# A change to a kernel

A Trainium2 kernel in raw Bass. Each change is traced through the code before it is run; then its result is given, and at the end why.

## The inputs

From the reference program:

~~~python
kernel_name = 'mk_seq_postln_d1_jaxref_r8_70a0e4'
~~~

The reference program's inputs, by name, type and shape:

~~~text
L0_attn_states: float32 [8, 256, 128]
L0_attn_Wq: float32 [128, 1024]
L0_attn_bq: float32 [1024]
L0_attn_Wk: float32 [128, 1024]
L0_attn_bk: float32 [1024]
L0_attn_Wv: float32 [128, 1024]
L0_attn_bv: float32 [1024]
L0_attn_Wo: float32 [1024, 128]
L0_attn_bo: float32 [128]
L0_ffn_centroids: float32 [8, 128]
L0_ffn_ln_g: float32 [8, 128]
L0_ffn_ln_b: float32 [8, 128]
L0_ffn_w1: float32 [8, 512, 128]
L0_ffn_b1: float32 [8, 512]
L0_ffn_w2: float32 [8, 128, 512]
L0_ffn_b2: float32 [8, 128]
~~~

## The kernel

This version passes the check below. Parts that the changes do not touch are left out, as marked.

~~~python
from contextlib import ExitStack
import concourse.bass as bass
from concourse import mybir
from concourse.alu_op_type import AluOpType as ALU
ACT = mybir.ActivationFunctionType
AX = mybir.AxisListType
F32 = mybir.dt.float32
F32R = mybir.dt.float32r
BF16 = mybir.dt.bfloat16
I32 = mybir.dt.int32
U32 = mybir.dt.uint32
P = 128
EPS = 1e-5
BLOCK_TILES = 4
# ... lines 15 to 27 stand in the diff
            plan.append(("ctxT", i))
        if i == 1:
            plan += [("v", u) for u in range(4)]
        if 2 <= i <= 5:
# ... lines 32 to 38 stand in the diff
def attention_moe(nc, x, Wq, bq, Wk, bk, Wv, bv, Wo, bo, cen, ln_g, ln_b, w1, b1, w2, b2, out):
    B, S, D = x.shape
    HD = Wq.shape[1]
    E, F, _ = w1.shape
    N = B * S
    DH = 64
    C = HD // P
    BLOCKS = N // BLOCK
    FK = F // P
    TILES = N // P + E
    DV = DH + 1
    WBC = F + FK + 2
    SLOTS = E * N + PAD_TILES * P
    assert (S, D, DH * 2, C, BLOCK) == (2 * P, P, P, 8, 2 * S) and TILES % LOADS == 0
# ... lines 53 to 55 left out
    with ExitStack() as ctx:
        def sb(name, shape, dt=F32):
            return ctx.enter_context(nc.sbuf_tensor(name, shape, dt))
        def sem(name):
            return ctx.enter_context(nc.semaphore(name))
        ps_scores = ctx.enter_context(nc.psum_tensor("ps_scores", [P, 4, 512], F32))
        ps_ctx = ctx.enter_context(nc.psum_tensor("ps_ctx", [P, 2, 512], F32))
        ps_work = ctx.enter_context(nc.psum_tensor("ps_work", [P, 2, 512], F32))
        ident = sb("ident", [P, P])
        seen_keys = sb("seen_keys", [P, P])
        before = sb("before", [P, P], BF16)
# ... lines 67 to 74 left out
        small_rows = sb("small_rows", [P, P])
        small = sb("small", [P, P])
        bv_parts = sb("bv_parts", [64, HD], F32R)
        b2_all = sb("b2_all", [P, E, D])
        x_in = sb("x_in", [P, BLOCK_TILES, D])
# ... lines 80 to 82 left out
        w_hi = [sb(f"w_hi{n}", [P, HD], F32R) for n in range(4)]
        w_lo = [sb(f"w_lo{n}", [P, HD], F32R) for n in range(4)]
        qT = sb("qT", [P, 2, BLOCK])
        kT = sb("kT", [P, 2, BLOCK])
# ... lines 87 to 92 left out
        aT = sb("aT", [P, BLOCK])
        bv_row = probs[0:1, 0, 0:HD]
        y = sb("y", [P, BLOCK_TILES, D])
        stats = sb("stats", [P, BLOCK_TILES, 6])
        mv = sb("mv", [P, BLOCK_TILES, 2])
        var_eps = sb("var_eps", [P, BLOCK_TILES, 1])
        minus_half = sb("minus_half", [P, BLOCK_TILES, 1])
        rstd = sb("rstd", [P, BLOCK_TILES, 1])
        pay = sb("pay", [P, BLOCK_TILES, ROW])
        x1T = sb("x1T", [P, BLOCK])
        cenT = sb("cenT", [P, E])
# ... lines 104 to 110 left out
        seen = sb("seen", [P, BLOCK_TILES + 1, E], BF16)
# ... lines 112 to 116 left out
        w1n = sb("w1n", [P, E * FK, D])
        w2n = sb("w2n", [P, E, F])
        wb = sb("wb", [P, E * WBC])
        w2T = sb("w2T", [P, E * F])
        stage = wb[:, 0:4 * HD]
# ... lines 122 to 126 left out
        past = sb("past", [P, TILES, E])
        past_t = sb("past_t", [P, TILES, E])
        exp_of = sb("exp_of", [P, TILES])
        skipped = sb("skipped", [P, TILES])
# ... lines 131 to 157 stand in the diff
        small_ready = sem("small_ready")
        slots_filled = sem("slots_filled")
        wproj_split = sem("wproj_split")
# ... lines 161 to 165 left out
        exp_done = sem("exp_done")
        probs_ready = sem("probs_ready")
        ctx_ready = sem("ctx_ready")
        ctx_normed = sem("ctx_normed")
# ... lines 170 to 178 stand in the diff
        top_ready = sem("top_ready")
        expneg_ready = sem("expneg_ready")
        chosen_ready = sem("chosen_ready")
        slot_ready = sem("slot_ready")
        scatter_begun = sem("scatter_begun")
        scattered = sem("scattered")
        turned = sem("turned")
# ... lines 186 to 192 stand in the diff
        hin_ready = sem("hin_ready")
        h_filled = sem("h_filled")
        hT_ready = sem("hT_ready")
# ... lines 196 to 198 left out
        stored = [sem(f"stored{n}") for n in range(LOADS)]
        first_plan, steady_plan = work_plan(True), work_plan(False)
        assert len(first_plan) % 2 == 0 and len(steady_plan) % 2 == 0
        def work(s, kind, i=0):
            if isinstance(s, str):
                plan, base = TAIL_PLAN, (len(first_plan) + (BLOCKS - 1) * len(steady_plan)) // 2
            elif isinstance(s, int) and s == 0:
                plan, base = first_plan, 0
            else:
                plan, base = steady_plan, (s - 1) * (len(steady_plan) // 2) + len(first_plan) // 2
            k = plan.index((kind, i))
            return k % 2, base + (k // 2 + 1)
        def wait(eng, s, value):
            if isinstance(value, int) and value <= 0:
                return
            eng.wait_ge(s, value)
        BQ, BK, BO, B1, LG, LB, CEN = 0, C, 2 * C, 2 * C + 1, 2 * C + 1 + E * FK, 2 * C + 1 + E * FK + E, 2 * C + 1 + E * FK + 2 * E
        SMALL = CEN + E
        N_SMALL = 7
        block = ctx.enter_context(nc.Block())
        @block.sync
        def _(sp):
            def x_tiles(s):
# ... lines 222 to 230 stand in the diff
            sp.dma_start(b2_all[:].rearrange("p e d -> p (e d)"),
                         b2.rearrange("e d -> (e d)").partition_broadcast(P)).then_inc(wffn_loaded, 16)
            sp.wait_ge(consts_ready, 1)
# ... lines 234 to 236 left out
            for n in range(4):
                sp.dma_start(view[:, n * per:(n + 1) * per, :],
                             fill[:].unsqueeze(1).broadcast_to([P, per, ROW])).then_inc(slots_filled, 16)
            def body(s):
                b, n = work(s - 1, "xT")
                sp.wait_ge(work_drained[b], n)
                sp.dma_start(x_in[:], x_tiles(s)).then_inc(x_loaded, 16)
                wait(sp, y_ready, s - 1)
                sp.dma_start(x_res[:], x_tiles(s - 1)).then_inc(xres_loaded, 16)
            body(1)
            with sp.Fori(2, BLOCKS) as s:
                body(s)
            sp.wait_ge(y_ready, BLOCKS - 1)
# ... lines 250 to 260 stand in the diff
            def link(ins):
# ... lines 262 to 280 stand in the diff
            link(pool.memset(seen_keys[:], 1.0))
            link(pool.affine_select(out=seen_keys[:], in_=seen_keys[:], compare_op=ALU.is_ge, fill=0.0, base=0,
                                    pattern=[[1, P]], channel_multiplier=-1))
# ... lines 284 to 286 left out
            pool.iota(tile_ids[:], pattern=[[1, TILES]], base=0, channel_multiplier=0, allow_small_or_imprecise_dtypes=True)
# ... lines 288 to 291 left out
            link(pool.memset(vals[:, :, :, DH:DV], 1.0))
            link(pool.memset(pay[:], 0.0))
            link(pool.memset(minus_half[:], -0.5))
            link(pool.memset(eps[:], EPS))
# ... lines 296 to 315 stand in the diff
                for t in range(BLOCK_TILES):
                    pool.indirect_dma_start(slots, bass.IndirectOffsetOnAxis(ap=slot_i[:, t:t + 1], axis=0),
                                            pay[:, t, :], None, bounds_check=SLOTS - 1,
                                            oob_is_err=False).then_inc(scattered, 16)
            def body(s, first=False):
                for i in range(8):
# ... lines 322 to 328 stand in the diff
            pool.wait_ge(slots_filled, 64)
# ... lines 330 to 352 stand in the diff
        def _(act):
            def tanh_qk(s, i):
                par = i % 2
                for kind, dst, base in (("q", qT, BQ), ("k", kT, BK)):
                    b, n = work(s, kind, i)
                    act.wait_ge(work_filled[b], n)
                    act.activation(dst[:, par, :], ps_work[:, b, :], ACT.Tanh,
                                   bias=small[:, base + i:base + i + 1]).then_inc(work_drained[b], 1)
            def tanh_v(s, u):
# ... lines 362 to 364 left out
                act.activation(vals[:, t, half * C:(half + 1) * C, 0:DH],
                               ps_work[:, b, :].rearrange("p (h d) -> p h d", d=DH), ACT.Tanh).then_inc(work_drained[b], 1)
            def exp_scores(g, par):
                act.wait_ge(scores_ready, g + 1)
                ps = ps_scores[:].rearrange("p (h z) c -> p h z c", h=2)
                act.activation(probs[:, par, 0:2 * BLOCK].rearrange("p (h c) -> p h c", h=2), ps[:, :, 0, :],
                               ACT.Exp, scale=DH ** -0.5).then_inc(exp_done, 1)
                act.activation(probs[:, par, 2 * BLOCK:3 * BLOCK].rearrange("p (h c) -> p h c", h=2),
                               ps[:, :, 1, 0:S], ACT.Exp, scale=DH ** -0.5).then_inc(exp_done, 1)
            def tanh_out(s):
                b, n = work(s, "proj")
                act.wait_ge(work_filled[b], n)
                act.activation(aT[:], ps_work[:, b, :], ACT.Tanh, bias=small[:, BO:BO + 1]).then_inc(work_drained[b], 1)
            def copy_x1T(s):
                b, n = work(s, "x1T")
                act.wait_ge(work_filled[b], n)
                act.copy(x1T[:], ps_work[:, b, :]).then_inc(work_drained[b], 1)
            def exp_gate(blk):
                act.wait_ge(top_ready, blk + 1)
                act.activation(exp_neg[:], top[:, :, 0:1], ACT.Exp, scale=-1.0).then_inc(expneg_ready, 1)
            def body(s, first=False):
# ... lines 386 to 391 stand in the diff
                        for u in range(4):
                            tanh_v(s, u)
                    if 2 <= i <= 5:
                        tanh_v(s, i + 2)
                    if i == 5 and not first:
# ... lines 397 to 403 stand in the diff
            body(0, True)
            with act.Fori(1, BLOCKS) as s:
                body(s)
            exp_scores(8 * BLOCKS - 1, 1)
            wbv = wb[:].rearrange("p (e c) -> p e c", e=E)
            def drain_turned(n):
                act.wait_ge(turned, n + 1)
                dst = wbv[:, n, 0:F] if n < E else w2T[:, (n - E) * F:(n - E + 1) * F]
                act.copy(dst, ps_scores[:, n % 4, :]).then_inc(turn_drained, 1)
# ... lines 413 to 420 left out
            exp_gate(BLOCKS - 1)
            def relu(j):
# ... lines 423 to 443 stand in the diff
            def link(ins):
# ... lines 445 to 462 stand in the diff
                link(dve.tensor_copy(xT_hi[:], ps_work[:, b, :]))
                dve.tensor_tensor(xT_lo[:], ps_work[:, b, :], xT_hi[:], ALU.subtract).then_inc(work_drained[b], 1)
            def normalise(g, par):
                dve.wait_ge(ctx_ready, g + 1)
                c = ps_ctx[:, :, 0:BLOCK_TILES * DV].rearrange("p h (t e) -> p h t e", e=DV)
                link(dve.reciprocal(rden[:], c[:, :, :, DH:DV]))
                dve.tensor_tensor(ctxn[:, par].rearrange("p t h d -> p h t d"), c[:, :, :, 0:DH],
                                  rden[:].broadcast_to([P, 2, BLOCK_TILES, DH]), ALU.mult).then_inc(ctx_normed, 1)
            def split_cT(s, i, c):
                b, n = work(s, "ctxT", i)
                dve.wait_ge(work_filled[b], n)
                link(dve.tensor_copy(cT_hi[:, c, :], ps_work[:, b, :]))
                dve.tensor_tensor(cT_lo[:, c, :], ps_work[:, b, :], cT_hi[:, c, :], ALU.subtract).then_inc(work_drained[b], 1)
            def layer_norm_1(s, blk):
                b, n = work(s, "attn")
                dve.wait_ge(work_filled[b], n)
                dve.wait_ge(xres_loaded, 16 * (blk + 1))
                dve.tensor_tensor(y[:].rearrange("p t d -> p (t d)"), ps_work[:, b, :],
                                  x_res[:].rearrange("p t d -> p (t d)"), ALU.add).then_inc(work_drained[b], 1)
                dve.wait_ge(work_drained[b], n)
                for t in range(BLOCK_TILES):
                    last = dve.bn_stats(stats[:, t, :], y[:, t, :])
                link(last)
                dve.sem_inc(y_ready, 1)
                for t in range(BLOCK_TILES):
# ... lines 488 to 499 stand in the diff
                dve.tensor_copy(aff[:].rearrange("p t e -> p (t e)"),
                                ps_work[:, b, 0:BLOCK_TILES * E]).then_inc(work_drained[b], 1)
                dve.wait_ge(work_drained[b], n)
                for t in range(BLOCK_TILES):
                    last = dve.max(top[:, t, :], aff[:, t, :])
                last.then_inc(top_ready, 1)
                dve.wait_ge(top_ready, blk + 1)
                for t in range(BLOCK_TILES):
                    last = dve.max_index(top_at[:, t, :], top[:, t, :], aff[:, t, :])
                link(last)
                link(dve.tensor_copy(top_f[:], top_at[:, :, 0:1]))
                dve.tensor_copy(seen[:, 0, :], seen[:, BLOCK_TILES, :])
                link(dve.tensor_tensor(chosen[:], expert_ids[:].unsqueeze(1).broadcast_to([P, BLOCK_TILES, E]),
                                       top_f[:].broadcast_to([P, BLOCK_TILES, E]), ALU.is_equal))
                for t in range(BLOCK_TILES):
                    link(dve.tensor_tensor(seen[:, t + 1, :], seen[:, t, :], chosen[:, t, :], ALU.add))
                dve.sem_inc(chosen_ready, 1)
            def place(s, blk):
                b, n = work(s, "rank")
                dve.wait_ge(expneg_ready, blk + 1)
                link(dve.tensor_scalar(exp_one[:], exp_neg[:], 1.0, None, ALU.add))
                dve.reciprocal(pay[:, :, ALPHA:ALPHA + 1], exp_one[:])
                dve.tensor_copy(pay[:].bitcast(I32)[:, :, TOKEN:TOKEN + 1], token_f[:])
                dve.wait_ge(work_filled[b], n)
                dve.tensor_tensor(slot8[:], ps_work[:, b, 0:BLOCK_TILES * E].rearrange("p (t e) -> p t e", e=E),
                                  region[:].unsqueeze(1).broadcast_to([P, BLOCK_TILES, E]),
                                  ALU.add).then_inc(work_drained[b], 1)
                dve.wait_ge(work_drained[b], n)
                link(dve.tensor_tensor(slot8c[:], slot8[:], chosen[:], ALU.mult))
                link(dve.tensor_reduce(slot_f[:], slot8c[:], AX.X, ALU.add))
                dve.tensor_scalar(token_f[:], token_f[:], float(BLOCK), None, ALU.add)
                dve.tensor_copy(slot_i[:].unsqueeze(2), slot_f[:]).then_inc(slot_ready, 1)
            def body(s, first=False):
# ... lines 533 to 538 stand in the diff
                        split_cT(s, i, (i + 5) % 8)
# ... lines 540 to 545 stand in the diff
                            place(s, s - 1)
            body(0, True)
            for s in range(1, BLOCKS):
                body(s)
            normalise(8 * BLOCKS - 2, 0)
            split_cT("tail", 0, C - 3)
            normalise(8 * BLOCKS - 1, 1)
            split_cT("tail", 1, C - 2)
            split_cT("tail", 2, C - 1)
            wbv = wb[:].rearrange("p (e c) -> p e c", e=E)
            dve.tensor_copy(wbv[:, :, F:F + FK], small[:, B1:B1 + E * FK].rearrange("p (e k) -> p e k", e=E))
# ... lines 557 to 562 stand in the diff
            dve.wait_ge(work_filled[b], n)
            link(dve.tensor_copy(n_e[:], ps_work[:, b, 0:E]))
            link(dve.tensor_tensor(over[:], n_e[:].unsqueeze(2).broadcast_to([P, E, 16]),
                                   thresholds[:].unsqueeze(1).broadcast_to([P, E, 16]), ALU.is_gt))
            link(dve.tensor_reduce(tiles_e[:].unsqueeze(2), over[:], AX.X, ALU.add))
            link(dve.tensor_tensor(ends8[:], upto[:], tiles_e[:].unsqueeze(1).broadcast_to([P, E, E]), ALU.mult))
            link(dve.tensor_reduce(ends[:].unsqueeze(2), ends8[:], AX.X, ALU.add))
            link(dve.tensor_tensor(past[:], tile_ids[:].unsqueeze(2).broadcast_to([P, TILES, E]),
                                   ends[:].unsqueeze(1).broadcast_to([P, TILES, E]), ALU.is_ge))
            dve.tensor_reduce(exp_of[:].unsqueeze(2), past[:], AX.X, ALU.add)
            link(dve.tensor_tensor(past_t[:], past[:], tiles_e[:].unsqueeze(1).broadcast_to([P, TILES, E]), ALU.mult))
            link(dve.tensor_reduce(skipped[:].unsqueeze(2), past_t[:], AX.X, ALU.add))
            link(dve.tensor_tensor(row_of[:], tile_ids[:], skipped[:], ALU.subtract))
            link(dve.tensor_scalar(row_of2[:], row_of[:], float(P), None, ALU.mult))
            dve.tensor_scalar(table[:, 0, :], exp_of[:], float(E - 1), None, ALU.min)
            link(dve.scalar_tensor_tensor(out=table[:, 1, :], in0=exp_of[:], scalar=float(N), in1=row_of2[:],
# ... lines 579 to 623 stand in the diff
                b, n = work(s, kind, i)
                wait(pe, work_drained[b], n - 1)
                return b
            def transposes(b, tiles):
                for t in range(BLOCK_TILES):
                    last = pe.transpose(ps_work[:, b, t * P:(t + 1) * P], tiles[t], ident[:])
                last.then_inc(work_filled[b], 1)
# ... lines 631 to 634 left out
            def turn_x(s):
                pe.wait_ge(x_loaded, 16 * (s + 1))
                b = fill_work(s, "xT")
                transposes(b, [x_in[:, t, :] for t in range(BLOCK_TILES)])
            def drained(s, kind, i=0):
# ... lines 640 to 646 stand in the diff
                    cols = slice(i * P, (i + 1) * P)
# ... lines 648 to 653 stand in the diff
                pe.matmul(ps_work[:, b, :], ones_rows[:], bv_parts[:, cols], start=True, stop=False)
                product3(ps_work[:, b, :], (xT_hi[:, toks], xT_lo[:, toks]), (w_hi[2][:, cols], w_lo[2][:, cols]),
                         start=False).then_inc(work_filled[b], 1)
            def scores(g, par, s, i):
                if isinstance(s, str):
                    for kind in "qk":
                        b, n = work(BLOCKS - 1, kind, 7)
                        pe.wait_ge(work_drained[b], n)
                elif i:
                    drained(s, "q", i - 1)
                    drained(s, "k", i - 1)
# ... lines 665 to 678 stand in the diff
            def drained_before(s):
                for kind in "qk":
# ... lines 681 to 683 left out
            def contexts(g, par, pair):
                pe.wait_ge(probs_ready, 2 * (g + 1))
                wait(pe, ctx_normed, g)
                for hh in range(2):
                    h = 2 * pair + hh
                    first = probs[:, par, hh * BLOCK:(hh + 1) * BLOCK]
                    second = probs[:, par, 2 * BLOCK + hh * S:2 * BLOCK + (hh + 1) * S]
                    for bb in range(2):
# ... lines 692 to 695 left out
                        last = pe.matmul(o1, second[:, bb * P:(bb + 1) * P], vals[:, t1, h, :],
                                         start=False, stop=True)
                last.then_inc(ctx_ready, 1)
# ... lines 699 to 702 left out
            def project_out(s):
# ... lines 704 to 708 left out
                for c in range(C):
                    cols = slice(c * P, (c + 1) * P)
                    last = product3(ps_work[:, b, :], (w_hi[3][:, cols], w_lo[3][:, cols]),
                                    (cT_hi[:, c, :], cT_lo[:, c, :]), start=(c == 0), stop=(c == C - 1))
                last.then_inc(work_filled[b], 1)
# ... lines 714 to 717 left out
            def turn_x1(s, blk):
                pe.wait_ge(x1_ready, blk + 1)
                b = fill_work(s, "x1T")
                transposes(b, [pay[:, t, 0:D] for t in range(BLOCK_TILES)])
            def affinities(s):
                drained(s, "x1T")
                b = fill_work(s, "aff")
                for t in range(BLOCK_TILES):
                    last = pe.matmul(ps_work[:, b, t * E:(t + 1) * E], x1T[:, t * P:(t + 1) * P], cenT[:],
                                     start=True, stop=True)
                last.then_inc(work_filled[b], 1)
            def ranks(s, blk):
                pe.wait_ge(chosen_ready, blk + 1)
                b = fill_work(s, "rank")
                o = ps_work[:, b, 0:BLOCK_TILES * E]
                pe.matmul(o, before[:], chosen[:].rearrange("p t e -> p (t e)"), start=True, stop=False)
                pe.matmul(o, ones[:], seen[:, 0:BLOCK_TILES, :].rearrange("p t e -> p (t e)"), start=False,
                          stop=True).then_inc(work_filled[b], 1)
            def body(s, first=False):
                for i in range(8):
                    if i == 0:
# ... lines 739 to 744 stand in the diff
                            drained(s, "v", 2)
                        if i == 6:
                            drained(s, "v", 7)
                            drained(s, "v", 6)
                        contexts(8 * s - 2 + i, i % 2, (i - 2) % 8)
                    if i == 3 and not first:
                        project_out(s)
                    if i >= 3 or not first:
                        turn_ctx(s, i, 8 * s - 3 + i, (i + 1) % 2)
                    if i == 1:
                        for u in range(4):
                            project_v(s, u)
                    if 2 <= i <= 5:
                        project_v(s, i + 2)
                    if not first:
                        if i == 4:
                            turn_attn(s)
                        if i == 5:
                            turn_x1(s, s - 1)
                        if i == 6:
# ... lines 765 to 778 stand in the diff
                pe.wait_ge(exp_done, 16 * BLOCKS)
                if n >= 4:
                    pe.wait_ge(turn_drained, n - 3)
                for k in range(FK):
                    src = w1n[:, n * FK + k, :] if n < E else w2n[:, n - E, k * P:(k + 1) * P]
                    last = pe.transpose(ps_scores[:, n % 4, k * P:(k + 1) * P], src, ident[:])
                last.then_inc(turned, 1)
            scores(8 * BLOCKS - 1, 1, "tail", 0)
            contexts(8 * BLOCKS - 2, 0, C - 2)
            turn_ctx("tail", 0, 8 * BLOCKS - 3, 1)
            pe.wait_ge(wffn_loaded, 48)
            contexts(8 * BLOCKS - 1, 1, C - 1)
            turn_ctx("tail", 1, 8 * BLOCKS - 2, 0)
# ... lines 792 to 802 left out
            turn_x1("tail", BLOCKS - 1)
            affinities("tail")
            ranks("tail", BLOCKS - 1)
            b = fill_work("tail", "count")
            pe.matmul(ps_work[:, b, 0:E], ones[:], seen[:, BLOCK_TILES, :], start=True, stop=True).then_inc(work_filled[b], 1)
            def turn_n(j):
                pe.wait_ge(nrm_ready, j + 1)
                if j >= 2:
                    pe.wait_ge(hin_ready, j - 1)
                pe.transpose(ps_work[:, j % 2, 0:P], nrm[:, j % 2, :], ident[:]).then_inc(nT_filled, 1)
            def up(j):
                pe.wait_ge(hin_ready, j + 1)
# ... lines 815 to 821 stand in the diff
                e = pe.value_load(table[0:1, 0, j:j + 1], min_val=0, max_val=E - 1)
                pe.wait_ge(hT_ready, FK * (j + 1))
                if j >= 2:
                    pe.wait_ge(f_drained, j - 1)
                for k in range(FK):
                    last = pe.matmul(ps_scores[:, 2 + j % 2, 0:D], hT[:, j % 2, k * P:(k + 1) * P],
                                     w2T[:, bass.ds(e * F + k * P, D)], start=(k == 0), stop=(k == FK - 1))
                last.then_inc(f_filled, 1)
            pe.wait_ge(turn_drained, 2 * E)
            pe.wait_ge(table_ready, 1)
            for j in range(-1, TILES + 1):
                if j + 1 < TILES:
# ... lines 834 to 860 left out
~~~

## The check

Each version is built for the chip and then run in the instruction-level simulator with its race detector on. The run must end, and the outputs must be finite and agree with the reference within bounds. A version can fail by a data race, a semaphore race, a deadlock, NaN or inf, wrong values, a read of memory that it has not written, or a refusal by the build. The simulator fills memory that was never written with NaN and refuses most reads of bytes that still belong to an earlier tile. The race detector takes semaphore waits and drains, with what follows from them, as order. Queue order serves between TensorE's matmuls and transposes, except in the row-tile case below; on another engine it does not order a compute instruction's write after an earlier compute instruction's read, whatever the distance. It also counts as data races, when nothing orders them, two engines on one PSUM bank and 32-partition quadrant, reads included; two matmuls from different row tiles of one tiling mode into one bank and quadrant; and two Pool instructions in which different Q7 cores both read or both write the same 16 partitions, the cores being counted from each operand's start partition. A wait on an engine's compute instruction covers its earlier compute instructions. Most reads of SBUF or PSUM bytes last written under another tensor's name are refused, padding included.

## Change 1, to the kernel above

~~~diff
--- before.py
+++ after.py
@@ -15,13 +15,15 @@
 BLOCK = BLOCK_TILES * P
 PAD_TILES = 8
 ROW = P + 4
-ALPHA, TOKEN = P, P + 1
-LOADS = 4
+ALPHA, TOKEN, MEAN, RSTD = P, P + 1, P + 2, P + 3
+LOADS = 8
+RING = 4
 def work_plan(first):
     plan = []
     for i in range(8):
         if i == 0:
             plan.append(("xT", 0))
+        plan += [("q", i), ("k", i)]
         if i == 3 and not first:
             plan.append(("proj", 0))
         if i >= 3 or not first:
@@ -32,7 +34,6 @@
             plan.append(("v", i + 2))
         if not first:
             plan += {4: [("attn", 0)], 5: [("x1T", 0)], 6: [("aff", 0)], 7: [("rank", 0)]}.get(i, [])
-        plan += [("q", i), ("k", i)]
     return plan
 TAIL_PLAN = [("ctxT", 0), ("ctxT", 1), ("ctxT", 2), ("proj", 0), ("attn", 0), ("x1T", 0), ("aff", 0),
              ("rank", 0), ("count", 0)]
@@ -131,27 +132,31 @@
         row_of = sb("row_of", [P, TILES])
         row_of2 = sb("row_of2", [P, TILES])
         table = sb("table", [P, 2, TILES], I32)
-        xg = sb("xg", [P, LOADS, ROW])
-        wst = sb("wst", [P, 2, WBC])
-        st2 = sb("st2", [P, 2, 6])
-        mv2 = sb("mv2", [P, 2, 2])
-        xx = x_in
-        sd2 = sb("sd2", [P, 2, 1])
+        free = [w1n[:].rearrange("p n d -> p (n d)"), w2n[:].rearrange("p n d -> p (n d)")]
+        taken = [0, 0]
+        def over_weights(side, parts, width):
+            at = taken[side]
+            taken[side] += parts * width
+            return free[side][:, at:taken[side]].rearrange("p (a d) -> p a d", a=parts)
+        wst = over_weights(0, RING, WBC)
+        xx = over_weights(0, RING, D)
+        fin = over_weights(0, RING, D)
+        xg = over_weights(1, LOADS, ROW)
+        nrm = over_weights(1, 2, D)
+        hin = over_weights(1, 2, P)
+        hT = over_weights(1, 2, FK * P)
+        fy = over_weights(1, 2, D)
+        fz = over_weights(1, 2, D)
         sd3 = sb("sd3", [P, 2, 1])
-        rs2 = sb("rs2", [P, 2, 1])
-        eps = sb("eps", [P, 1])
-        hT = qT
-        nrm, hin, fy, fz = (kT[:, n // 2, (n % 2) * 2 * D:(n % 2 + 1) * 2 * D].rearrange("p (a d) -> p a d", a=2)
-                            for n in range(4))
         st3 = sb("st3", [P, 2, 6])
         mv3 = sb("mv3", [P, 2, 2])
         rs3 = sb("rs3", [P, 2, 1])
-        fin = aT[:, 0:2 * D].rearrange("p (a d) -> p a d", a=2)
+        eps = sb("eps", [P, 1])
         consts_ready = sem("consts_ready")
         memset_done = sem("memset_done")
         x_loaded = sem("x_loaded")
         xres_loaded = sem("xres_loaded")
-        wproj_loaded = sem("wproj_loaded")
+        wproj_loaded = [sem(f"wproj_loaded{n}") for n in range(4)]
         small_loaded = sem("small_loaded")
         wffn_loaded = sem("wffn_loaded")
         small_turned = sem("small_turned")
@@ -170,9 +175,7 @@
         y_ready = sem("y_ready")
         var_ready = sem("var_ready")
         rstd_ready = sem("rstd_ready")
-        mvin_ready = sem("mvin_ready")
         mvout_ready = sem("mvout_ready")
-        sdin_ready = sem("sdin_ready")
         sdout_ready = sem("sdout_ready")
         x1_ready = sem("x1_ready")
         x1T_ready = sem("x1T_ready")
@@ -186,7 +189,10 @@
         turn_drained = sem("turn_drained")
         table_ready = sem("table_ready")
         slots_loaded = [sem(f"slots_loaded{n}") for n in range(LOADS)]
-        wst_ready = sem("wst_ready")
+        wst_loaded = [sem(f"wst_loaded{n}") for n in range(RING)]
+        fz_ready = sem("fz_ready")
+        st3_ready = sem("st3_ready")
+        rs3_ready = sem("rs3_ready")
         nrm_ready = sem("nrm_ready")
         twice_ready = sem("twice_ready")
         nT_filled = sem("nT_filled")
@@ -222,9 +228,10 @@
                 return x_rows[bass.ds(s * BLOCK, BLOCK), :].rearrange("(t p) d -> p t d", p=P)
             sp.dma_start(x_in[:], x_tiles(0)).then_inc(x_loaded, 16)
             for n, w in enumerate((Wq, Wk, Wv)):
-                sp.dma_start(stage[:, n * HD:(n + 1) * HD], w).then_inc(wproj_loaded, 16)
+                sp.dma_start(stage[:, n * HD:(n + 1) * HD], w).then_inc(wproj_loaded[n], 16)
             sp.dma_start(stage[:, 3 * HD:4 * HD].rearrange("p (c d) -> p c d", c=C),
-                         Wo.rearrange("(c p) d -> p c d", p=P)).then_inc(wproj_loaded, 16)
+                         Wo.rearrange("(c p) d -> p c d", p=P)).then_inc(wproj_loaded[3], 16)
+            sp.wait_ge(exp_done, 2)
             sp.dma_start(w1n[:].rearrange("p (e k) d -> p e k d", e=E),
                          w1.rearrange("e (k p) d -> p e k d", p=P)).then_inc(wffn_loaded, 16)
             sp.dma_start(w2n[:], w2.rearrange("e d f -> d e f")).then_inc(wffn_loaded, 16)
@@ -250,11 +257,16 @@
             sp.dma_start(x_res[:], x_tiles(BLOCKS - 1)).then_inc(xres_loaded, 16)
             sp.wait_ge(table_ready, 1)
             sp.wait_ge(scattered, 16 * BLOCKS * BLOCK_TILES)
+            sp.wait_ge(turn_drained, 2 * E)
             for j in range(TILES):
                 row = sp.value_load(table[0:1, 1, j:j + 1], min_val=0, max_val=SLOTS - P)
+                e = sp.value_load(table[0:1, 0, j:j + 1], min_val=0, max_val=E - 1)
                 if j >= LOADS:
                     sp.wait_ge(stored[j % LOADS], 16 * (j // LOADS))
                 sp.dma_start(xg[:, j % LOADS, :], slots[bass.ds(row, P), :]).then_inc(slots_loaded[j % LOADS], 16)
+                if j >= RING:
+                    sp.wait_ge(hT_ready, FK * (j - RING + 1))
+                sp.dma_start(wst[:, j % RING, :], wb[:, bass.ds(e * WBC, WBC)]).then_inc(wst_loaded[j % RING], 16)
         @block.gpsimd
         def _(pool):
             count = [0]
@@ -262,19 +274,13 @@
                 count[0] += 1
                 ins.then_inc(pool_step, 1)
                 pool.wait_ge(pool_step, count[0])
+            pool.memset(small_rows[:], 0.0).then_inc(memset_done, 1)
             link(pool.memset(fill[:], 0.0))
             link(pool.iota(fill[:].bitcast(I32)[:, TOKEN:TOKEN + 1], pattern=[[0, 1]], base=N, channel_multiplier=1))
             pool.nop().then_inc(consts_ready, 1)
-            pool.memset(small_rows[:], 0.0).then_inc(memset_done, 1)
             link(pool.memset(ident[:], 0.0))
             link(pool.affine_select(out=ident[:], in_=ident[:], compare_op=ALU.not_equal, fill=1.0, base=0,
                                     pattern=[[-1, P]], channel_multiplier=1))
-            pool.wait_ge(memset_done, 1)
-            for row, n, src in ((BQ, C, bq.rearrange("(c p) -> c p", p=P)), (BK, C, bk.rearrange("(c p) -> c p", p=P)),
-                                (BO, 1, bo.rearrange("(c p) -> c p", p=P)), (B1, E * FK, b1.rearrange("e (k p) -> (e k) p", p=P)),
-                                (LG, E, ln_g), (LB, E, ln_b), (CEN, E, cen)):
-                pool.dma_start(small_rows[row:row + n, :], src).then_inc(small_loaded, 16)
-            pool.dma_start(bv_row, bv.rearrange("(o n) -> o n", o=1)).then_inc(small_loaded, 16)
             link(pool.memset(ones[:], 1.0))
             link(pool.affine_select(out=before[:], in_=ones[:], compare_op=ALU.is_gt, fill=0.0, base=0,
                                     pattern=[[1, P]], channel_multiplier=-1))
@@ -296,20 +302,16 @@
             link(pool.memset(bv_parts[:].bitcast(F32), 0.0))
             link(pool.memset(ones_rows[:].bitcast(F32), 1.0))
             pool.nop().then_inc(consts_ready, 1)
-            pool.wait_ge(wproj_loaded, 64)
-            for n in (2, 3):
-                src = stage[:, n * HD:(n + 1) * HD]
-                link(pool.tensor_copy(w_hi[n][:], src))
-                pool.tensor_tensor(w_lo[n][:], src, w_hi[n][:], ALU.subtract).then_inc(wproj_split, 1)
             def mask(g, par):
                 for part, (start, end, step) in enumerate(((0, 2 * BLOCK, S), (2 * BLOCK, 3 * BLOCK, P))):
                     pool.wait_ge(exp_done, 2 * g + part + 1)
                     v = probs[:, par, start:end].rearrange("p (n q) -> p n q", q=step)[:, :, 0:P]
                     pool.tensor_tensor(v, v, seen_keys[:].unsqueeze(1).broadcast_to([P, 4, P]),
                                        ALU.mult).then_inc(probs_ready, 1)
-            def root(b):
-                pool.wait_ge(var_ready, b + 1)
-                pool.tensor_tensor(rstd[:], var_eps[:], minus_half[:], ALU.pow).then_inc(rstd_ready, 1)
+            def root(b, inner):
+                pool.wait_ge(var_ready, 2 * b + inner + 1)
+                pool.tensor_tensor(pay[:, :, RSTD:RSTD + 1] if inner else rstd[:], var_eps[:], minus_half[:],
+                                   ALU.pow).then_inc(rstd_ready, 1)
             def scatter(b):
                 pool.wait_ge(slot_ready, b + 1)
                 pool.sem_inc(scatter_begun, 1)
@@ -322,7 +324,9 @@
                     if i or not first:
                         mask(8 * s - 1 + i, (i + 1) % 2)
                     if i == 4 and not first:
-                        root(s - 1)
+                        root(s - 1, 0)
+                    if i == 5 and not first:
+                        root(s - 1, 1)
                 if not first:
                     scatter(s - 1)
             body(0, True)
@@ -330,23 +334,14 @@
             with pool.Fori(1, BLOCKS) as s:
                 body(s)
             mask(8 * BLOCKS - 1, 1)
-            root(BLOCKS - 1)
+            root(BLOCKS - 1, 0)
+            root(BLOCKS - 1, 1)
             scatter(BLOCKS - 1)
-            pool.wait_ge(table_ready, 1)
-            pool.wait_ge(turn_drained, 2 * E)
-            def store(j):
+            for j in range(TILES):
                 pool.wait_ge(fin_ready, j + 1)
                 pool.indirect_dma_start(out_rows, bass.IndirectOffsetOnAxis(
-                    ap=xg[:].bitcast(U32)[:, j % LOADS, TOKEN:TOKEN + 1], axis=0), fin[:, j % 2, :], None,
+                    ap=xg.bitcast(U32)[:, j % LOADS, TOKEN:TOKEN + 1], axis=0), fin[:, j % RING, :], None,
                     bounds_check=N - 1, oob_is_err=False).then_inc(stored[j % LOADS], 16)
-            for j in range(TILES + 2):
-                if j < TILES:
-                    if j >= 2:
-                        pool.wait_ge(hT_ready, FK * (j - 1))
-                    e = pool.value_load(table[0:1, 0, j:j + 1], min_val=0, max_val=E - 1)
-                    pool.tensor_copy(wst[:, j % 2, :], wb[:, bass.ds(e * WBC, WBC)]).then_inc(wst_ready, 1)
-                if j >= 2:
-                    store(j - 2)
             for q in range(LOADS):
                 pool.wait_ge(stored[q], 16 * (TILES // LOADS))
         @block.scalar
@@ -386,6 +381,7 @@
                 for i in range(8):
                     if i or not first:
                         exp_scores(8 * s - 1 + i, (i + 1) % 2)
+                    tanh_qk(s, i)
                     if i == 3 and not first:
                         tanh_out(s)
                     if i == 1:
@@ -397,7 +393,12 @@
                         copy_x1T(s)
                     if i == 7 and not first:
                         exp_gate(s - 1)
-                    tanh_qk(s, i)
+            act.wait_ge(memset_done, 1)
+            for row, n, src in ((BQ, C, bq.rearrange("(c p) -> c p", p=P)), (BK, C, bk.rearrange("(c p) -> c p", p=P)),
+                                (BO, 1, bo.rearrange("(c p) -> c p", p=P)), (B1, E * FK, b1.rearrange("e (k p) -> (e k) p", p=P)),
+                                (LG, E, ln_g), (LB, E, ln_b), (CEN, E, cen)):
+                act.dma_start(small_rows[row:row + n, :], src).then_inc(small_loaded, 16)
+            act.dma_start(bv_row, bv.rearrange("(o n) -> o n", o=1)).then_inc(small_loaded, 16)
             act.wait_ge(small_turned, 1)
             act.copy(small[:, 0:SMALL], ps_ctx[:, 0, 0:SMALL]).then_inc(small_ready, 1)
             act.wait_ge(small_ready, 1)
@@ -423,21 +424,19 @@
                 act.wait_ge(h_filled, j + 1)
                 for k in range(FK):
                     act.activation(hT[:, j % 2, k * P:(k + 1) * P], ps_scores[:, j % 2, k * P:(k + 1) * P], ACT.Relu,
-                                   bias=wst[:, j % 2, F + k:F + k + 1]).then_inc(hT_ready, 1)
-            for j in range(-1, TILES + 1):
-                if j + 1 < TILES:
-                    q = (j + 1) % LOADS
-                    act.wait_ge(slots_loaded[q], 16 * ((j + 1) // LOADS + 1))
-                    act.mul(xx[:, q, :], xg[:, q, 0:D], 2.0).then_inc(twice_ready, 1)
-                    act.wait_ge(mvin_ready, j + 2)
-                    act.activation(sd2[:, (j + 1) % 2, :], mv2[:, (j + 1) % 2, 1:2], ACT.Sqrt,
-                                   bias=eps[:]).then_inc(sdin_ready, 1)
-                if 0 <= j < TILES:
+                                   bias=wst[:, j % RING, F + k:F + k + 1]).then_inc(hT_ready, 1)
+            def twice(j):
+                act.wait_ge(slots_loaded[j % LOADS], 16 * (j // LOADS + 1))
+                act.mul(xx[:, j % RING, :], xg[:, j % LOADS, 0:D], 2.0).then_inc(twice_ready, 1)
+            def deviation(j):
+                act.wait_ge(mvout_ready, j + 1)
+                act.activation(sd3[:, j % 2, :], mv3[:, j % 2, 1:2], ACT.Sqrt, bias=eps[:]).then_inc(sdout_ready, 1)
+            for j in range(TILES + 3):
+                if j < TILES:
                     relu(j)
-                if j >= 1:
-                    act.wait_ge(mvout_ready, j)
-                    act.activation(sd3[:, (j - 1) % 2, :], mv3[:, (j - 1) % 2, 1:2], ACT.Sqrt,
-                                   bias=eps[:]).then_inc(sdout_ready, 1)
+                    twice(j)
+                if 2 <= j < TILES + 2:
+                    deviation(j - 2)
         @block.vector
         def _(dve):
             count = [0]
@@ -445,18 +444,15 @@
                 count[0] = count[0] + 1
                 ins.then_inc(dve_step, 1)
                 dve.wait_ge(dve_step, count[0])
-            dve.wait_ge(wproj_loaded, 64)
-            for n in (0, 1):
+            dve.wait_ge(consts_ready, 2)
+            dve.wait_ge(small_loaded, 16 * (N_SMALL + 1))
+            link(dve.tensor_copy(bv_parts[0:1, :], bv_row))
+            dve.tensor_tensor(bv_parts[32:33, :], bv_row, bv_parts[0:1, :], ALU.subtract).then_inc(wproj_split, 1)
+            for n in range(3):
+                dve.wait_ge(wproj_loaded[n], 16)
                 src = stage[:, n * HD:(n + 1) * HD]
                 link(dve.tensor_copy(w_hi[n][:], src))
                 dve.tensor_tensor(w_lo[n][:], src, w_hi[n][:], ALU.subtract).then_inc(wproj_split, 1)
-            dve.wait_ge(small_ready, 1)
-            dve.wait_ge(consts_ready, 2)
-            dve.wait_ge(small_loaded, 16 * (N_SMALL + 1))
-            link(dve.tensor_copy(cenT[:], small[:, CEN:CEN + E]))
-            link(dve.tensor_copy(bv_parts[0:1, :], bv_row))
-            dve.tensor_tensor(bv_parts[32:33, :], bv_row, bv_parts[0:1, :], ALU.subtract).then_inc(wproj_split, 1)
-            link(dve.memset(seen[:, BLOCK_TILES, :], 0.0))
             def split_xT(s):
                 b, n = work(s, "xT")
                 dve.wait_ge(work_filled[b], n)
@@ -488,12 +484,22 @@
                     last = dve.bn_aggr(mv[:, t, :], stats[:, t, :])
                 link(last)
                 dve.tensor_scalar(var_eps[:], mv[:, :, 1:2], EPS, None, ALU.add).then_inc(var_ready, 1)
-                dve.wait_ge(rstd_ready, blk + 1)
+                dve.wait_ge(rstd_ready, 2 * blk + 1)
                 wait(dve, scattered, 16 * BLOCK_TILES * blk)
                 for t in range(BLOCK_TILES):
                     last = dve.tensor_scalar(pay[:, t, 0:D], y[:, t, :], mv[:, t, 0:1], rstd[:, t, :],
                                              ALU.subtract, ALU.mult)
                 last.then_inc(x1_ready, 1)
+            def inner_stats(blk):
+                dve.wait_ge(x1_ready, blk + 1)
+                for t in range(BLOCK_TILES):
+                    last = dve.bn_stats(stats[:, t, :], pay[:, t, 0:D])
+                link(last)
+                for t in range(BLOCK_TILES):
+                    last = dve.bn_aggr(mv[:, t, :], stats[:, t, :])
+                link(last)
+                dve.tensor_copy(pay[:, :, MEAN:MEAN + 1], mv[:, :, 0:1])
+                dve.tensor_scalar(var_eps[:], mv[:, :, 1:2], EPS, None, ALU.add).then_inc(var_ready, 1)
             def choose(s, blk):
                 b, n = work(s, "aff")
                 dve.wait_ge(work_filled[b], n)
@@ -533,6 +539,14 @@
                 for i in range(8):
                     if i == 0:
                         split_xT(s)
+                    if i == 2 and first:
+                        dve.wait_ge(wproj_loaded[3], 16)
+                        src = stage[:, 3 * HD:4 * HD]
+                        link(dve.tensor_copy(w_hi[3][:], src))
+                        dve.tensor_tensor(w_lo[3][:], src, w_hi[3][:], ALU.subtract).then_inc(wproj_split, 1)
+                        dve.wait_ge(small_ready, 1)
+                        dve.tensor_copy(cenT[:], small[:, CEN:CEN + E])
+                        link(dve.memset(seen[:, BLOCK_TILES, :], 0.0))
                     if i >= 2 or not first:
                         normalise(8 * s - 2 + i, i % 2)
                     if i >= 3 or not first:
@@ -540,6 +554,8 @@
                     if not first:
                         if i == 4:
                             layer_norm_1(s, s - 1)
+                        if i == 5:
+                            inner_stats(s - 1)
                         if i == 6:
                             choose(s, s - 1)
                         if i == 7:
@@ -557,6 +573,7 @@
             dve.tensor_copy(wbv[:, :, F + FK:F + FK + 1], small[:, LG:LG + E].unsqueeze(2))
             dve.tensor_copy(wbv[:, :, F + FK + 1:F + FK + 2], small[:, LB:LB + E].unsqueeze(2))
             layer_norm_1("tail", BLOCKS - 1)
+            inner_stats(BLOCKS - 1)
             choose("tail", BLOCKS - 1)
             place("tail", BLOCKS - 1)
             b, n = work("tail", "count")
@@ -579,45 +596,49 @@
                                           op0=ALU.mult, op1=ALU.add))
             dve.sem_inc(table_ready, 1)
             def norm_in(j):
-                p, q = j % 2, j % LOADS
+                q = j % LOADS
                 dve.wait_ge(slots_loaded[q], 16 * (j // LOADS + 1))
-                link(dve.bn_stats(st2[:, p, :], xg[:, q, 0:D]))
-                dve.bn_aggr(mv2[:, p, :], st2[:, p, :]).then_inc(mvin_ready, 1)
-                dve.wait_ge(sdin_ready, j + 1)
-                link(dve.reciprocal(rs2[:, p, :], sd2[:, p, :]))
-                dve.tensor_scalar(nrm[:, p, :], xg[:, q, 0:D], mv2[:, p, 0:1], rs2[:, p, :], ALU.subtract,
-                                  ALU.mult).then_inc(nrm_ready, 1)
+                dve.tensor_scalar(nrm[:, j % 2, :], xg[:, q, 0:D], xg[:, q, MEAN:MEAN + 1], xg[:, q, RSTD:RSTD + 1],
+                                  ALU.subtract, ALU.mult).then_inc(nrm_ready, 1)
             def scale_in(j):
-                p = j % 2
+                p, w = j % 2, wst[:, j % RING, :]
                 dve.wait_ge(nT_filled, j + 1)
-                dve.wait_ge(wst_ready, j + 1)
-                dve.tensor_scalar(hin[:, p, :], ps_work[:, p, 0:P], wst[:, p, F + FK:F + FK + 1],
-                                  wst[:, p, F + FK + 1:F + FK + 2], ALU.mult, ALU.add).then_inc(hin_ready, 1)
-            def norm_out(j):
-                p, q = j % 2, j % LOADS
+                dve.wait_ge(wst_loaded[j % RING], 16 * (j // RING + 1))
+                dve.tensor_scalar(hin[:, p, :], ps_work[:, p, 0:P], w[:, F + FK:F + FK + 1],
+                                  w[:, F + FK + 1:F + FK + 2], ALU.mult, ALU.add).then_inc(hin_ready, 1)
+            def add_b2(j):
                 e = dve.value_load(table[0:1, 0, j:j + 1], min_val=0, max_val=E - 1)
                 dve.wait_ge(f_filled, j + 1)
-                dve.tensor_tensor(fy[:, p, :], ps_scores[:, 2 + p, 0:D],
+                dve.tensor_tensor(fy[:, j % 2, :], ps_scores[:, 2 + j % 2, 0:D],
                                   b2_all[:].rearrange("p e d -> p (e d)")[:, bass.ds(e * D, D)],
                                   ALU.add).then_inc(f_drained, 1)
+            def residual(j):
                 dve.wait_ge(f_drained, j + 1)
                 dve.wait_ge(twice_ready, j + 1)
-                link(dve.scalar_tensor_tensor(out=fz[:, p, :], in0=fy[:, p, :], scalar=xg[:, q, ALPHA:ALPHA + 1],
-                                              in1=xx[:, q, :], op0=ALU.mult, op1=ALU.add))
-                link(dve.bn_stats(st3[:, p, :], fz[:, p, :]))
-                dve.bn_aggr(mv3[:, p, :], st3[:, p, :]).then_inc(mvout_ready, 1)
+                dve.scalar_tensor_tensor(out=fz[:, j % 2, :], in0=fy[:, j % 2, :],
+                                         scalar=xg[:, j % LOADS, ALPHA:ALPHA + 1], in1=xx[:, j % RING, :],
+                                         op0=ALU.mult, op1=ALU.add).then_inc(fz_ready, 1)
+            def stats_out(j):
+                dve.wait_ge(fz_ready, j + 1)
+                dve.bn_stats(st3[:, j % 2, :], fz[:, j % 2, :]).then_inc(st3_ready, 1)
+            def moments_out(j):
+                dve.wait_ge(st3_ready, j + 1)
+                dve.bn_aggr(mv3[:, j % 2, :], st3[:, j % 2, :]).then_inc(mvout_ready, 1)
+            def inverse_out(j):
                 dve.wait_ge(sdout_ready, j + 1)
-                link(dve.reciprocal(rs3[:, p, :], sd3[:, p, :]))
-                if j >= 2:
-                    dve.wait_ge(stored[(j - 2) % LOADS], 16 * ((j - 2) // LOADS + 1))
-                dve.tensor_scalar(fin[:, p, :], fz[:, p, :], mv3[:, p, 0:1], rs3[:, p, :], ALU.subtract,
+                dve.reciprocal(rs3[:, j % 2, :], sd3[:, j % 2, :]).then_inc(rs3_ready, 1)
+            def norm_out(j):
+                p = j % 2
+                dve.wait_ge(rs3_ready, j + 1)
+                if j >= RING:
+                    dve.wait_ge(stored[(j - RING) % LOADS], 16 * ((j - RING) // LOADS + 1))
+                dve.tensor_scalar(fin[:, j % RING, :], fz[:, p, :], mv3[:, p, 0:1], rs3[:, p, :], ALU.subtract,
                                   ALU.mult).then_inc(fin_ready, 1)
-            for j in range(-1, TILES + 1):
-                if j + 1 < TILES:
-                    norm_in(j + 1)
-                    scale_in(j + 1)
-                if j >= 1:
-                    norm_out(j - 1)
+            for j in range(-2, TILES + 3):
+                for stage_of, at in ((scale_in, j + 1), (add_b2, j - 2), (norm_in, j + 2), (inverse_out, j - 3),
+                                     (residual, j - 2), (norm_out, j - 3), (stats_out, j - 2), (moments_out, j - 2)):
+                    if 0 <= at < TILES:
+                        stage_of(at)
         @block.tensor
         def _(pe):
             def fill_work(s, kind, i=0):
@@ -640,7 +661,11 @@
                 b, n = work(s, kind, i)
                 pe.wait_ge(work_drained[b], n)
             def project_qk(s, i):
+                if isinstance(s, int) and i == 0:
+                    pe.wait_ge(small_ready, 1)
                 for w, kind in enumerate(("q", "k")):
+                    if isinstance(s, int) and i == 0:
+                        pe.wait_ge(wproj_split, w + 2)
                     b = fill_work(s, kind, i)
                     if i == 0:
                         drained(s, "xT")
@@ -648,6 +673,8 @@
                     product3(ps_work[:, b, :], (w_hi[w][:, cols], w_lo[w][:, cols]),
                              (xT_hi[:], xT_lo[:])).then_inc(work_filled[b], 1)
             def project_v(s, u):
+                if isinstance(s, int) and u == 0:
+                    pe.wait_ge(wproj_split, 4)
                 b = fill_work(s, "v", u)
                 t, half = u % 4, u // 4
                 toks, cols = slice(t * P, (t + 1) * P), slice(half * 512, (half + 1) * 512)
@@ -665,14 +692,16 @@
                 else:
                     drained_before(s)
                 wait(pe, exp_done, 2 * g)
-                for hh in range(2):
-                    rows = slice(hh * DH, (hh + 1) * DH)
-                    for bb in range(2):
-                        o = bb * S
+                for bb in range(2):
+                    o = bb * S
+                    for hh in range(2):
+                        rows = slice(hh * DH, (hh + 1) * DH)
                         pe.matmul(ps_scores[:, 2 * hh, o:o + S], kT[rows, par, o:o + P], qT[rows, par, o:o + S],
                                   start=True, stop=True)
-                    for bb in range(2):
-                        o = bb * S + P
+                for bb in range(2):
+                    o = bb * S + P
+                    for hh in range(2):
+                        rows = slice(hh * DH, (hh + 1) * DH)
                         last = pe.matmul(ps_scores[:, 2 * hh + 1, bb * P:(bb + 1) * P], kT[rows, par, o:o + P],
                                          qT[rows, par, o:o + P], start=True, stop=True)
                 last.then_inc(scores_ready, 1)
@@ -739,6 +768,7 @@
                         turn_x(s)
                     if i or not first:
                         scores(8 * s - 1 + i, (i + 1) % 2, s, i)
+                    project_qk(s, i)
                     if i >= 2 or not first:
                         if i == 2:
                             drained(s, "v", 3)
@@ -765,14 +795,12 @@
                             affinities(s)
                         if i == 7:
                             ranks(s, s - 1)
-                    project_qk(s, i)
-            pe.wait_ge(consts_ready, 1)
             pe.wait_ge(pool_step, 4)
             pe.wait_ge(small_loaded, 16 * (N_SMALL + 1))
             pe.transpose(ps_ctx[:, 0, 0:P], small_rows[:], ident[:]).then_inc(small_turned, 1)
             pe.wait_ge(consts_ready, 2)
+            body(0, True)
             pe.wait_ge(wproj_split, 5)
-            body(0, True)
             with pe.Fori(1, BLOCKS) as s:
                 body(s)
             def turn_weights(n):
@@ -815,7 +843,7 @@
                 if j >= 2:
                     pe.wait_ge(hT_ready, FK * (j - 1))
                 for k in range(FK):
-                    last = pe.matmul(ps_scores[:, j % 2, k * P:(k + 1) * P], wst[:, j % 2, k * P:(k + 1) * P],
+                    last = pe.matmul(ps_scores[:, j % 2, k * P:(k + 1) * P], wst[:, j % RING, k * P:(k + 1) * P],
                                      hin[:, j % 2, :], start=True, stop=True)
                 last.then_inc(h_filled, 1)
             def down(j):
~~~

### Trace

1. The diff in order.
- Constants: MEAN and RSTD columns of `pay`; LOADS 8, RING 4; "q","k" move earlier in `work_plan`.
- Tiles: `wst`, `xx`, `fin` lie over `w1n`; `xg`, `nrm`, `hin`, `hT`, `fy`, `fz` over `w2n`. `wproj_loaded` becomes four semaphores; `wst_loaded`, `fz_ready`, `st3_ready`, `rs3_ready` are new.
- sync: FFN loads wait `exp_done` 2; `wst` is now filled by DMA from `wb`.
- gpsimd: small loads and weight splits leave; `root` runs twice per block; the tail only stores.
- scalar: small loads arrive, `tanh_qk` moves up, `twice` and `deviation` split.
- vector: splits reordered, `inner_stats` added, expert loop pipelined.
- tensor: staged `wproj_split` waits, reordered score matmuls, ring index in `up`.

2. Do the overlays fit? F=512 and FK=4 give WBC=518; taking E as 8 from the shape of `L0_ffn_w1`, each weight tile has 4096 columns. Side 0 takes 2072+512+512=3096. Side 1 takes 1056+256+256+1024+256+256=3104. The bytes keep the tensor names `w1n` and `w2n`. SP waits `turn_drained` 2*E before the first `xg` or `wst` DMA, so the turning transposes have finished reading. ACT, DVE and PE reach their overlay writes through `slots_loaded`.

3. Startup. `wproj_split` counts: `bv_parts` 1, Wq 2, Wk 3, Wv 4, Wo 5. `project_qk` waits `w + 2`, that is 2 and 3; `project_v` waits 4; the loop waits 5. `bv_row` shares `probs`; its DVE reads precede count 1, and the first Exp follows scores that need counts 2 and 3. PE waits `small_ready` before contexts reuse `ps_ctx`. The link count for `ident` is still 4. SP's wait for `exp_done` 2 needs only block 0 data already issued. No cycle.

4. Work buffers. The first plan has 1+16+8+5=30 entries, the steady one 1+16+8+8+1+4=38, both even, and PE's new call order matches. `tanh_qk(s, i)` writes `par` i%2 after `work_filled` of q_i, which PE raises after the scores that last read that half. The Trainium skill states that matmuls complete in program order, so this closes.

5. Expert loop, iteration j on DVE: scale_in(j+1), add_b2(j-2), norm_in(j+2), inverse_out(j-3), residual(j-2), norm_out(j-3), stats_out, moments_out.
- Is `fz` overwritten while norm_out(j-2) reads? residual(j) waits `f_drained` j+1, raised by DVE after that norm_out.
- `rs3`: inverse_out(j) waits `sdout_ready`, which follows moments_out(j), later than norm_out(j-2).
- `xx`: twice(j) follows relu(j), hence scale_in(j), hence residual(j-4).
- `wst`: SP at j=4 waits `hT_ready` 4, which covers up(0), scale_in(0) and the biases of relu(0).
- `xg`: j=8 waits `stored[0]` 16, which follows all readers.
- The last trip, j=TILES+2, does norm_out(TILES-1). deviation(TILES-1) runs at ACT trip TILES+1. Each wait is met by an earlier trip of its producer. PE's exact call order in that loop is left out; nothing printed contradicts it.

6. `layer_norm_1` and `inner_stats`. `var_ready` reaches 2b+1, then 2b+2. Is `var_eps` rewritten while root(b,0) reads? DVE waits `rstd_ready` 2*blk+1 first. Does the next block's write race root(b,1)? The masks after it raise `probs_ready`, PE then raises `ctx_ready`, and DVE's `normalise` waits for that. `mv` and `stats` are covered by `x1_ready` and links. Padding rows carry zeros in MEAN and RSTD, so they stay finite.

7. The new write of RSTD: `pool.tensor_tensor(pay[:, :, RSTD:RSTD + 1] if inner else rstd[:], ...).then_inc(rstd_ready, 1)`. Its reader is the scatter DMA, `pay[:, t, :]`, 132 columns wide. `scatter` only does `pool.wait_ge(slot_ready, b + 1)` and `pool.sem_inc(scatter_begun, 1)`. Does that order the DMA after the Pool write? Take the loop first, s=1: root(0,1) stands at i=5, and mask(13) follows at i=6. `probs_ready` 28 releases contexts(13) at PE's i=7, then `ctx_ready` releases normalise(13) on DVE at i=7, before place(1,0) raises `slot_ready`. So in the loop the write is ordered before the DMA.

8. The tail: `mask(8 * BLOCKS - 1, 1)`, `root(BLOCKS - 1, 0)`, `root(BLOCKS - 1, 1)`, `scatter(BLOCKS - 1)`. No mask follows the second root. Its increment brings `rstd_ready` to 2*BLOCKS. Who waits for that value? DVE's only wait is `2 * blk + 1`, at most 2*BLOCKS-1, met by the first root. `inner_stats` ends at `var_ready` and waits for nothing after it; `choose` and `place` wait for `work_filled`, `top_ready` and `expneg_ready`, none of which comes from the second root. The left-out tail lines are unchanged and this second count is new. So `slot_ready` BLOCKS can arrive with no knowledge of the RSTD write.

9. Could the Pool queue itself order it? The Trainium skill says a Pool instruction's completion gates what waits on its semaphore, and does not hold back the next Pool instruction across cores. Two Q7 cores build the descriptors, and the DMA then reads all 128 partitions. The earlier code also put `pool.wait_ge(memset_done, 1)` between a Pool memset and Pool DMAs onto the same rows. The pair of `pay[:, :, RSTD]` write and scatter read is therefore unordered in the last block, a read after write between Pool and a DMA queue.

10. Weighing. Space, startup, the ring counts and the deadlock checks close. The tail scatter's RSTD read is left with no wait in every schedule, even though the write usually lands long before in time; an order-based detector should report it regardless. Values would most likely be right. The forecast is a data race on `pay`; the remaining doubt is whether Pool queue order before its own DMA is accepted.

Verdict before the run: it fails with a data race (chance of passing: 27 in 100).

### Result

The version failed with a data race.

~~~text
RaceCondition: Single-core race (core 0)
READ(pay) without proper synchronization with prior op WRITE(pay) which is Pool instruction #111, but this READ is only synchronized with Pool instructions through #110. The current op is SDMA packets on SWDGE queue 0 (qPoolDynamic) engines 0,1,2,3,4,5,6,7,8,9,10,11,12,13,14,15 (#12 on engine 0).
Prior Instruction I-1070 :  PL TensorTensor wait:S[var_ready]>=8 out=[dt.float32@pay_set+131:[[528, 128], [132, 4]]] in=[dt.float32@var_eps_set:[[4, 128], [1, 4]], dt.float32@minus_half_set:[[4, 128], [1, 4]]] op=AluOpType.pow  update:S[rstd_ready]++1
Current Instruction I-1075 :  PL DMACopy out=[dt.float32@slots_set:[[132, 17408], [1, 132]]] in=[dt.float32@pay_set:[[528, 128], [1, 132]], dt.uint32@slot_i_set:[[4, 128], [1, 1]], R[Pool_val_17407_1073]] queue=qPoolDynamic mode=Copy oob_is_err=False cce_op=AluOpType.bypass single_packet=False ant_dge_precooked=False  update:S[scattered]+=16
~~~

## Trying a fix

Steps 8 and 9 found this fault. Instruction #111, I-1070, waits `var_ready` 8 and writes `pay` column 131, so it is `root(BLOCKS - 1, 1)`; I-1075 is the tail `scatter`, ordered only through #110. `scatter` must wait for `rstd_ready` 2*b+2, which also makes the loop explicit.

~~~diff
--- before.py
+++ after.py
@@ -315,4 +315,5 @@
             def scatter(b):
                 pool.wait_ge(slot_ready, b + 1)
+                pool.wait_ge(rstd_ready, 2 * b + 2)
                 pool.sem_inc(scatter_begun, 1)
                 for t in range(BLOCK_TILES):
~~~

Block b's second root raises `rstd_ready` to 2*b+2, so the new wait places the RSTD write before all four scatter DMAs, in the loop and in the tail. Pool has issued both roots before `scatter`, and their `var_ready` counts do not depend on it, so no cycle appears. Later increments follow the wait on Pool. The remaining risk is a fault in the expert loop, partly left out, that the early stop hid. Chance of passing: 85 in 100.

The patched version passed the check.

The run confirms that the added `pool.wait_ge(rstd_ready, 2 * b + 2)` ends the reported race and uncovers no further fault in the check; the patched version was not run on a chip. It cures the fault. In the loop the wait repeats an order that already existed. It gives up no part of the change; in the last block the scatter can no longer start before the second root completes.

## Why change 1 failed

The deciding rule, from the check and the Trainium skill's GPSIMD page, is that a Pool compute instruction's completion gates what waits on its semaphore or on that of a later Pool compute instruction, as in the loop, while queue position does not order the DMA.

Before the change, `root` wrote only `rstd`, which the scatter does not read. DVE waited for that root and then wrote `pay` itself, before it raised `slot_ready`. The new column is written by Pool, outside that chain.

The trace in hindsight. The forecast was right, and steps 8 and 9 decide it and hold. Step 7's loop chain also holds. Two side remarks are false. Step 2 gives PE overlay writes, while PE writes only PSUM and merely reads those tiles. Step 5 says that each wait is met by an earlier trip, while `residual`, `norm_out`, `stats_out` and `moments_out` wait on counts that DVE itself raises earlier in the same trip. Step 2 took E as 8; the message's 17408 rows equal 8*2048+1024, which fits. Step 5 rested on PE's left-out call order in the expert loop; the patched version's pass is consistent with it. The result settles the doubt left in step 10: Pool queue order before its own DMA is not accepted. No second fault showed.

To carry over. When an engine is given a new write that a DMA reads, even a DMA of its own queue, find the wait before that DMA that covers the write or a later compute instruction of that engine, or, for a DMA of its own queue, an explicit drain of that engine, and check the tail separately where a loop's later work supplied the order by chance.
